# A change to a kernel

A Trainium2 kernel in raw Bass. Each change is traced through the code before it is run; then its result is given, and at the end why.

## The inputs

The reference program's inputs, by name, type and shape:

~~~text
L0_attn_x: float32 [32, 256, 128]
L0_attn_w_qkv: float32 [384, 128]
L0_attn_w_out: float32 [128, 128]
L0_attn_b_out: float32 [128]
L0_attn_random_features: float32 [64, 8]
L0_ffn_wqkv: float32 [2, 128, 1536]
L0_ffn_q_scale: float32 [2, 64]
L0_ffn_k_scale: float32 [2, 64]
L0_ffn_wo: float32 [2, 512, 128]
L0_ffn_ln_g: float32 [2, 128]
L0_ffn_ln_b: float32 [2, 128]
L0_ffn_w1: float32 [2, 128, 682]
L0_ffn_b1: float32 [2, 682]
L0_ffn_w2: float32 [2, 341, 128]
L0_ffn_b2: float32 [2, 128]
~~~

## The kernel

This version passes the check below. Parts that the changes do not touch are left out, as marked.

~~~python
from contextlib import ExitStack
import numpy as np
import concourse.bass as bass
from concourse import mybir
F32 = mybir.dt.float32
BF16 = mybir.dt.bfloat16
ALU = mybir.AluOpType
ACT = mybir.ActivationFunctionType
AX = mybir.AxisListType
P = 128
TPB = 2
ROWS = 257
HEADS_A, DIM_A, FEAT = 16, 8, 64
GH = 8
HEADS, DH, WIN = 8, 64, 64
UH = 4
EPS_LN, EPS_A = 1e-5, 1e-6
# ... lines 18 to 36 left out
    before = np.where(i > j, MASKED, 0.0)
# ... lines 38 to 55 left out
def build(nc, x, w_qkv, w_out, b_out, rf, wqkv, q_scale, k_scale, wo, ln_g, ln_b, w1, b1, w2, b2, out,
          upto=5):
    B, N, D = x.shape
    assert N == TPB * P and D == P
# ... lines 60 to 64 left out
    tabs_np = rotary_tables(N)
# ... lines 66 to 71 left out
    with ExitStack() as ctx:
# ... lines 73 to 76 left out
        x1_d = nc.dram_tensor("x1_d", [B, N, D], F32, kind="Internal").ap()
# ... lines 78 to 92 left out
        wT = sb("wT", [P, 4, P])
# ... lines 94 to 105 left out
        bank = [pairs[n // 2][:, 512 * (n % 2):512 * (n % 2) + 512] for n in range(8)]
# ... lines 107 to 134 left out
        def late_loads(sp, part):
            if not 0 <= part <= 2 * L:
                return
            if part == 0:
# ... lines 139 to 145 left out
            l = (part - 1) // 2
            if part % 2 == 1:
# ... lines 148 to 171 left out
        def setup_vector(dve):
            nc.vector.memset(zrow[:], 0.0).then_inc(set_id, 1)
            nc.vector.memset(kvb[:], 0.0).then_inc(set_done, 1)
            nc.vector.memset(vaug[:], 1.0).then_inc(set_done, 1)
# ... lines 176 to 180 left out
            for c in range(4):
                dve.wait_ge(set_ps, c + 1)
                nc.vector.tensor_copy(wT[:, c, :], bank[c][:, 0:P]).then_inc(set_done, 1)
            dve.wait_ge(set_ps, 5)
            nc.vector.tensor_tensor(rfa[:].rearrange("p (h f) -> p h f", f=FEAT),
                                    bank[4][:, 0:FEAT].unsqueeze(1).broadcast_to([P, 4, FEAT]),
                                    hones[:, P:P + 4].unsqueeze(2).broadcast_to([P, 4, FEAT]), ALU.mult
                                    ).then_inc(set_done, 1)
            dve.wait_ge(set_done, 2 + 1 + 5)
            nc.vector.tensor_tensor(rfx[:], rfa[:], rfn[:], ALU.add).then_inc(set_done, 1)
        N_SET = 2 + 1 + 6
        N_LATE = N_SET + 1 + 4 * L
        def setup_late(dve, part):
            if part == 0:
                dve.wait_ge(late_in, n_late[0])
                nc.vector.tensor_copy(masks[:], masks_f[:]).then_inc(set_done, 1)
            elif part in range(1, L + 1):
                l = part - 1
                for a in range(4):
                    s = scales[:, 2 * l + a // 2, a % 2, :].unsqueeze(1).broadcast_to([P, TPB, DH])
                    nc.vector.tensor_tensor(ltab[:, l, a], tabs[:, a], s, ALU.mult).then_inc(set_done, 1)
# ... lines 202 to 216 left out
        kvb = sb("kvb", [P, 2, 4, 2, 32])
        vaug = sb("vaug", [P, 2, TPB, GH, 2, 16])
        nrm = sb("nrm", [P, 2 * N])
# ... lines 220 to 229 left out
        a_xT = sa("a_xT", [P, 2, N])
        qkT = sa("qkT", [P, 2 * N])
        qkm = sa("qkm", [P, 2, 2 * N])
        xn2 = sa("xn2", [P, 2, 2, 2, N])
        a_sq = sa("a_sq", [P, 2 * N])
        kf = sa("kf", [P, TPB, 2 * GH * FEAT])
        qf = sa("qf", [P, GH, N])
        a_rd = sa("a_rd", [P, N])
        a_oT = sa("a_oT", [P, N])
        a_exp = sa("a_exp", [P, 1])
        a_y = sa("a_y", [P, TPB, D])
        xr = sa("xr", [P, 2, TPB, D])
        a_y2 = sa("a_y2", [P, TPB, D])
        a_rr = sa("a_rr", [P, N])
        a_kvT = sa("a_kvT", [P, N])
        a_st2, a_st3 = (sa(f"a_st{k}", [P, TPB, 6]) for k in (2, 3))
        a_mv2, a_mv3 = (sa(f"a_mv{k}", [P, TPB, 2]) for k in (2, 3))
        a_ve2, a_ve3, a_rs2, a_rs3 = (sa(k, [P, TPB]) for k in ("a_ve2", "a_ve3", "a_rs2", "a_rs3"))
        a_x1 = sa("a_x1", [P, 2, TPB, D])
        A = {k: sem("A_" + k) for k in (
            "x_in0", "x_in1", "st", "mv", "ve", "rs", "xn", "xT_ps", "xT", "qk_ps", "v_ps", "sq", "v", "ss_ps",
            "ss", "nrm", "qkm", "xn2", "kf_ps", "kf", "qf_ps", "qf", "kv_ps", "kv", "o_ps", "rd", "o", "oT_ps", "oT", "w_ps",
            "y", "xr_in0", "xr_in1", "kvT_ps", "kvT", "rs_xn", "mv2", "mv3", "st2", "ve2", "rs2", "yn", "x1", "st3", "ve3", "rs3", "yo", "out0", "out1")}
# ... lines 253 to 298 left out
        T = {k: sem("T_" + k) for k in (
            "h_in0", "h_in1", "y_in0", "y_in1", "ve0", "ve1", "hT_ps", "hT", "q_ps", "k_ps", "v_ps", "qs", "ks", "v",
            "ss", "ssm", "rr", "qm", "qrot", "km", "ka", "krot", "qT_ps", "qT", "kT_ps", "kT", "s_ps", "mx", "nb",
            "pe", "po", "le", "lo", "ne", "no", "pe_ps", "po_ps", "pTe", "pTo", "o_ps", "oT", "w_ps", "yn",
            "out0", "out1")}
        G = {k: sem("F_" + k) for k in (
            "in0", "in1", "y_in0", "y_in1", "x1_in0", "x1_in1", "st", "mv", "ve", "rs", "xn", "hT_ps", "hT", "g_ps", "a_ps", "g", "u", "yb", "w_ps", "yn",
            "st2", "mv2", "ve2", "rs2", "ln", "o", "out0", "out1")}
        def until(eng, s, v):
            if isinstance(v, int) and v <= 0:
                return
            eng.wait_ge(s, v)
        def apart(eng):
            eng.sem_inc(passed, 1)
        def inv_std(pool, ve, rs, mv, stats_ready, v, ve_sem, rs_sem):
            until(pool, stats_ready, v)
            apart(pool)
            nc.gpsimd.tensor_scalar(ve, mv, EPS_LN, None, ALU.add).then_inc(ve_sem, 1)
            pool.wait_ge(ve_sem, v)
            nc.gpsimd.tensor_tensor(rs, ve, half_neg[:, 0:ve.shape[-1]], ALU.pow).then_inc(rs_sem, 1)
        def stats(dve, src, st, mv, tiles, st_sem, v, mv_sem):
            for t in range(tiles):
                nc.vector.bn_stats(st[:, t, :], src[:, t, :]).then_inc(st_sem, 1)
            dve.wait_ge(st_sem, v)
            apart(dve)
            for t in range(tiles):
                i = nc.vector.bn_aggr(mv[:, t, :], st[:, t, :])
            i.then_inc(mv_sem, 1)
        def normal(dst, src, mv, rs, t):
            return nc.vector.tensor_scalar(dst[:, t, :], src[:, t, :], mv[:, t, 0:1], rs[:, t:t + 1],
                                           ALU.subtract, ALU.mult)
        class Stages:
            def __init__(self, i):
                def held(d):
                    return not isinstance(i, int) or 0 <= i - d < B
                self.load, self.pre, self.next, self.ahead = held(-4), held(-3), held(-2), held(-1)
                self.now, self.behind, self.tail, self.last = held(0), held(1), held(2), held(3)
        def steps(eng, step, between=None):
            def one(i, odd=True):
                step(i, Stages(i), odd=odd)
                if between and isinstance(i, int):
                    between(i)
            for i in range(-4, 6):
                one(i)
            with eng.Fori(6, B - 5, 2) as i:
                one(i, odd=False)
                one(i + 1, odd=True)
            for i in range(B - 4, B + 1):
                one(i)
        def par_of(i, odd):
            return i % 2 if isinstance(i, int) else int(odd)
        def a_sync(sp, i, on, odd=True, part=None):
            p = par_of(i, odd)
            if on.load and not (isinstance(i, int) and i < -2):
                until(sp, A["xn"], i + 3)
                sp.dma_start(xa[:, p], x[bass.ds(i + 4, 1)].rearrange("b (t p) d -> p (b t) d", p=P)
                             ).then_inc(A[f"x_in{p}"], 16)
            if on.behind and part in (None, 0):
                n = i - 1
                until(sp, A["x1"], n - 1)
                sp.dma_start(xr[:, 1 - p], x[bass.ds(n, 1)].rearrange("b (t p) d -> p (b t) d", p=P)
                             ).then_inc(A[f"xr_in{1 - p}"], 16)
            if on.last and part in (None, 1):
                n = i - 3
                sp.wait_ge(A["x1"], n + 1)
                sp.dma_start(x1_d[bass.ds(n, 1)].rearrange("b (t p) d -> p (b t) d", p=P), a_x1[:, 1 - p]
                             ).then_inc(A[f"out{1 - p}"], 16)
                sp.wait_ge(A["yo"], n + 1)
                sp.dma_start(y_d[0][bass.ds(n, 1), 1:ROWS, :].rearrange("b (t p) d -> p (b t) d", p=P),
                             a_yo[:, 1 - p]).then_inc(A[f"out{1 - p}"], 16)
        def a_pool(pool, i, on, odd=True, part=None):
            p = par_of(i, odd)
            k = i - 2
            n = i - 3
            if on.last and part in (None, 1):
                pool.wait_ge(A["yn"], n + 1)
                pool.wait_ge(A[f"xr_in{1 - p}"], 16 * half_count(n))
                until(pool, A[f"out{1 - p}"], 32 * (half_count(n) - 1))
                nc.gpsimd.tensor_tensor(a_x1[:, 1 - p], a_y2[:], xr[:, 1 - p], ALU.add).then_inc(A["x1"], 1)
            if on.tail and part in (None, 1):
                inv_std(pool, a_ve2[:], a_rs2[:], a_mv2[:, :, 1], A["mv2"], k + 1, A["ve2"], A["rs2"])
            if on.last and part in (None, 2):
                inv_std(pool, a_ve3[:], a_rs3[:], a_mv3[:, :, 1], A["mv3"], n + 1, A["ve3"], A["rs3"])
            if on.pre:
                inv_std(pool, a_ve[:], a_rs[:], a_mv[:, :, 1], A["mv"], i + 4, A["ve"], A["rs"])
            if on.ahead:
                pool.wait_ge(A["sq"], i + 2)
                until(pool, A["xn2"], 2 * i + 2)
                for a in range(2):
                    j = nc.gpsimd.tensor_tensor(qkm[:, a], qkT[:],
                                                hones[:, P + 4 + a:P + 5 + a].broadcast_to([P, 2 * N]), ALU.mult)
                j.then_inc(A["qkm"], 1)
            if on.last and part in (None, 2):
                pool.wait_ge(A["rs3"], n + 1)
                apart(pool)
                for t in range(TPB):
                    j = nc.gpsimd.tensor_scalar(a_yo[:, 1 - p, t, :], a_x1[:, 1 - p, t, :], a_mv3[:, t, 0:1],
                                                a_rs3[:, t:t + 1], ALU.subtract, ALU.mult)
                j.then_inc(A["yo"], 1)
        def a_act(act, i, on, odd=True):
            p = par_of(i, odd)
            n = i - 1
            if on.behind:
                act.wait_ge(A["qf_ps"], n + 1)
                until(act, A["o_ps"], n)
                for g in range(2):
                    nc.scalar.activation(qf[:, 4 * g:4 * g + 4].rearrange("p j n -> p (j n)"), psA[g], ACT.Exp
                                         ).then_inc(A["qf"], 1)
            if on.now:
# ... lines 408 to 419 stand in the diff
                until(act, A["kvT_ps"], i)
                for g in range(2):
                    nc.scalar.activation(kf[:, :, 512 * g:512 * g + 512].rearrange("p t (c n) -> p c t n", c=2),
                                         psA[g].rearrange("p (c t n) -> p c t n", c=2, t=TPB), ACT.Exp
                                         ).then_inc(A["kf"], 1)
            if on.ahead:
                act.wait_ge(A["qk_ps"], i + 2)
                nc.scalar.activation(a_sq[:], bank[4][:], ACT.Square)
                until(act, A["qkm"], i + 1)
                nc.scalar.copy(qkT[:], bank[4][:]).then_inc(A["sq"], 1)
            if on.next:
# ... lines 431 to 436 stand in the diff
            k = i - 2
            if on.behind:
                pe.wait_ge(A["kf"], 2 * n + 2)
                for a in range(2):
                    for c in range(4):
                        r = slice(32 * c, 32 * c + 32)
                        m = nc.tensor.matmul(bank[c][:, a * N:(a + 1) * N], rfx[r, a * P:(a + 1) * P],
                                             xn2[r, 1 - p, a, 0, :], start=True, stop=True)
                m.then_inc(A["qf_ps"], 1)
            if on.behind:
                pe.wait_ge(A["v"], n + 1)
                until(pe, A["kv"], n)
                for r in range(2):
                    for t in range(TPB):
                        for c in range(4):
                            j = 2 * c + r
                            m = nc.tensor.matmul(bank[5][32 * c:32 * c + 32, r * P:(r + 1) * P],
                                                 vaug[:, 1 - p, t, j].rearrange("p a e -> p (a e)"),
                                                 kf[:, t, j * P:(j + 1) * P],
                                                 start=(t == 0), stop=(t == TPB - 1))
                m.then_inc(A["kvT_ps"], 1)
            if on.now:
                pe.wait_ge(A["sq"], i + 1)
# ... lines 460 to 465 stand in the diff
                m.then_inc(A["w_ps"], 1)
            if on.behind:
                pe.wait_ge(A["kvT"], n + 1)
                for r in range(2):
# ... lines 470 to 488 stand in the diff
                    pe.wait_ge(A["xn2"], 2 * i + a + 1)
                    for t in range(TPB):
                        for c in range(4):
                            r = slice(32 * c, 32 * c + 32)
                            m = nc.tensor.matmul(bank[c][:, t * N + a * P:t * N + (a + 1) * P],
# ... lines 494 to 512 stand in the diff
                for t in range(TPB):
                    m = nc.tensor.transpose(bank[6][:, t * P:(t + 1) * P], a_xn[:, t, :], ident[:])
                m.then_inc(A["xT_ps"], 1)
        def a_dve(dve, i, on, odd=True, part=None):
            p = par_of(i, odd)
# ... lines 518 to 531 stand in the diff
                nc.vector.tensor_copy(a_kvT[:], bank[5][:, 0:N]).then_inc(A["kvT"], 1)
            if on.last and part in (None, 1):
                dve.wait_ge(A["rs2"], l + 1)
                until(dve, A["x1"], l)
                for t in range(TPB):
                    j = normal(a_y2, a_y, a_mv2, a_rs2, t)
                j.then_inc(A["yn"], 1)
            if on.tail and part in (None, 1):
                dve.wait_ge(A["w_ps"], k + 1)
                if on.last:
                    dve.wait_ge(A["yn"], l + 1)
                nc.vector.tensor_tensor(a_y[:], bank[7][:, 0:N].rearrange("p (t d) -> p t d", d=D),
                                        bout[:].unsqueeze(1).broadcast_to([P, TPB, D]), ALU.add).then_inc(A["y"], 1)
            if on.behind:
                dve.wait_ge(A["kv_ps"], n + 1)
                until(dve, A["o_ps"], n)
                kv = bank[5][:, N:N + 32 * GH].rearrange("p (r c a h e) -> p c r a h e", c=4, r=2, a=2, h=2)
                for h in range(2):
                    for r in range(2):
                        j = nc.vector.tensor_copy(
                            kvb[64 * h:64 * h + 64, :, :, r, 16 * r + 8 * h:16 * r + 8 * h + 8],
                            kv[64 * h:64 * h + 64, :, r, :, h, :].rearrange("p c a e -> p a c e"))
                j.then_inc(A["kv"], 1)
            if on.now:
                dve.wait_ge(A["nrm"], i + 1)
                dve.wait_ge(A["qkm"], i + 1)
                until(dve, A["qf_ps"], i - 1)
                for a in range(2):
# ... lines 560 to 565 stand in the diff
                for t in range(TPB):
                    j = normal(a_xn, xa[:, p], a_mv, a_rs, t)
                    if t == TPB - 1:
# ... lines 569 to 582 stand in the diff
                stats(dve, xa[:, 1 - p], a_st, a_mv, TPB, A["st"], 2 * (i + 4), A["mv"])
        def half_count(n):
            return n // 2 + 1
        class Tile:
            def __init__(self, l, i, p, s, lag):
                back, self.t = divmod(s - lag, 2)
                self.end = 2 * B * (l + 1)
                self.b = i + back
                self.live = not isinstance(i, int) or 0 <= self.b < B
                self.p = (p + back) % 2
                self.n = l * B + self.b
                self.x = 2 * self.n + self.t
                self.l = l
        def swapped(on, src, dst, l, a, t):
            s4 = src.rearrange("p (h c d) -> p h c d", c=2, d=DH // 2)[:, :, ::-1, :]
            d4 = dst.rearrange("p (h c d) -> p h c d", c=2, d=DH // 2)
            sin = ltab[:, l, a + 1, t, :].rearrange("p (c d) -> p c d", c=2).unsqueeze(1).broadcast_to(
                [P, HEADS, 2, DH // 2])
            return on.tensor_tensor(d4, s4, sin, ALU.mult)
        def straight(on, src, dst, l, a, t):
            cos = ltab[:, l, a, t, :].unsqueeze(1).broadcast_to([P, HEADS, DH])
            return on.tensor_tensor(dst.rearrange("p (h d) -> p h d", d=DH), src.rearrange("p (h d) -> p h d", d=DH),
                                    cos, ALU.mult)
        def passed_tile(eng, s, X, d):
            v = X.x + d + 1
            until(eng, s, min(v, X.end) if isinstance(v, int) else v)
        def t_sync(sp, l, i, p):
            def stored(b):
                if l == 0:
                    sp.wait_ge(A[f"out{b % 2}"], 32 * half_count(b))
                else:
                    m = b // 2
                    sp.wait_ge(G[f"out{m % 2}"], 32 * (M // 2) * (l - 1) + 32 * half_count(m))
            def load_h(b, q):
                n = l * B + b
                if isinstance(b, int) and b < 2:
                    stored(b)
                until(sp, T["hT_ps"], 2 * n - 2)
                for c, row in ((0, 1), (1, 0)):
                    sp.dma_start(hs[:, q, :, 64 * c:64 * c + 64],
                                 y_d[2 * l][bass.ds(b, 1), row:row + N, 64 * c:64 * c + 64].rearrange(
                                     "b (t p) d -> p (b t) d", p=P)).then_inc(T[f"h_in{q}"], 16)
            def load_y(b, q):
                until(sp, T["yn"], 2 * (l * B + b) - 2)
                sp.dma_start(yt[:, q], y_d[2 * l][bass.ds(b, 1), 1:ROWS, :].rearrange(
                    "b (t p) d -> p (b t) d", p=P)).then_inc(T[f"y_in{q}"], 16)
            def store(b, q):
                sp.wait_ge(T["yn"], 2 * (l * B + b) + 2)
                sp.dma_start(y_d[2 * l + 1][bass.ds(b, 1), 1:ROWS, :].rearrange("b (t p) d -> p (b t) d", p=P),
                             yn[:, q]).then_inc(T[f"out{q}"], 16)
            def early_values(X):
                if not X.live:
                    return
                sp.wait_ge(T["v"], X.x + 1)
                apart(sp)
                until(sp, T["o_ps"], 2 * X.n - 2)
                r = 64 * (1 - X.t)
                sp.dma_start(ve[r:r + 64, X.p], vt[r:r + 64, X.p, X.t]).then_inc(T[f"ve{X.p}"], 16)
            def held(b):
                return not isinstance(i, int) or 0 <= b < B
            if held(i + 1):
                load_h(i + 1, 1 - p)
            early_values(Tile(l, i, p, 0, 2))
            early_values(Tile(l, i, p, 1, 2))
            if held(i):
                load_y(i, p)
            if held(i - 2):
                store(i - 2, p)
        def t_pool(pool, l, i, p, s):
            def power(X):
                if not X.live:
                    return
                r = 2 * X.p + X.t
                pool.wait_ge(T["ss"], X.x + 1)
                apart(pool)
                nc.gpsimd.tensor_scalar(ss[:, r, :], ss[:, r, :], 1e-24, None, ALU.max).then_inc(T["ssm"], 1)
                pool.wait_ge(T["ssm"], X.x + 1)
                until(pool, T["po"], X.x - 3)
                nc.gpsimd.tensor_tensor(rr[:, r, :], ss[:, r, :], half_neg[:], ALU.pow).then_inc(T["rr"], 1)
            def norm_k(X):
# ... lines 663 to 667 left out
                nc.gpsimd.tensor_tensor(krot[:, X.t, :].rearrange("p (h d) -> p h d", d=DH),
                                        ka[:, X.t, :].rearrange("p (h d) -> p h d", d=DH),
                                        rr[:, 2 * X.p + X.t, HEADS:].unsqueeze(2).broadcast_to([P, HEADS, DH]),
                                        ALU.mult).then_inc(T["krot"], 1)
            def share(X, e):
# ... lines 673 to 675 left out
                nc.gpsimd.tensor_tensor(pr[:, e], pr[:, e], rl[:, e].unsqueeze(2).broadcast_to([P, UH, P]), ALU.mult
# ... lines 677 to 689 left out
        def t_act(act, l, i, p, s):
# ... lines 691 to 696 left out
            def turned_h(X):
# ... lines 698 to 700 left out
                until(act, T["v_ps"], X.x - 1)
                nc.scalar.copy(hT[:, X.t, :], bank[5][:, 0:P]).then_inc(T["hT"], 1)
            def values(X):
                if not X.live:
                    return
                act.wait_ge(T["v_ps"], X.x + 1)
                until(act, T["o_ps"], X.x - 2)
                nc.scalar.copy(vt[:, X.p, X.t].rearrange("p h d -> p (h d)"), v_bank(X)[:]).then_inc(T["v"], 1)
            def weighed(X):
                if not X.live:
                    return
                act.wait_ge(T["o_ps"], X.x + 1)
                until(act, T["w_ps"], X.x - 1)
                nc.scalar.copy(oT[:, X.t].rearrange("p j n -> p (j n)"), bank[4][:]).then_inc(T["oT"], 1)
            def turned_odd(X):
# ... lines 716 to 718 left out
                until(act, T["o_ps"], X.x)
                nc.scalar.copy(pT[:, 1].rearrange("p j n -> p (j n)"), bank[3][:]).then_inc(T["pTo"], 1)
# ... lines 721 to 726 left out
            def turned_even(X):
# ... lines 728 to 730 left out
                until(act, T["o_ps"], X.x)
                nc.scalar.copy(pT[:, 0].rearrange("p j n -> p (j n)"), bank[2][:]).then_inc(T["pTe"], 1)
# ... lines 733 to 743 left out
            def turned_k(X):
# ... lines 745 to 748 left out
                nc.scalar.copy(kT[:, X.p, :, 1 - X.t, :], bank[3][:].rearrange("p (j n) -> p j n", n=P)
# ... lines 750 to 760 left out
        def t_dve(dve, l, i, p, s):
            def inverse(X, e):
# ... lines 763 to 766 left out
                nc.vector.reciprocal(rl[:, e], ls[:, e]).then_inc(T[("le", "lo")[e]], 1)
            def sums(X):
# ... lines 769 to 773 left out
                nc.vector.tensor_reduce(ss[:, 2 * X.p + X.t, :], sq[:].rearrange("p (h d) -> p h d", d=DH), AX.X,
                                        ALU.add).then_inc(T["ss"], 1)
# ... lines 776 to 782 left out
            def add_k(X):
# ... lines 784 to 787 left out
                nc.vector.tensor_tensor(ka[:, X.t, :], m1k[:], m2k[:], ALU.add).then_inc(T["ka"], 1)
            def add_q(X):
# ... lines 790 to 793 left out
                nc.vector.tensor_tensor(qrot[:, X.t, :], m1q[:], m2q[:], ALU.add).then_inc(T["qrot"], 1)
            def minus_peak(X):
# ... lines 796 to 799 left out
                nc.vector.scalar_tensor_tensor(
                    out=nb[:, X.t].rearrange("p (e j) -> p e j", e=2), in0=mx[:].rearrange("p (e j) -> p e j", e=2),
                    scalar=-1.0, in1=rr[:, 2 * X.p + X.t, 0:HEADS].rearrange("p (j e) -> p e j", e=2),
                    op0=ALU.mult, op1=ALU.mult).then_inc(T["nb"], 1)
# ... lines 804 to 822 left out
            def residual(X):
# ... lines 824 to 828 left out
                dve.wait_ge(T["w_ps"], X.x + 1)
                nc.vector.tensor_tensor(yn[:, X.p, X.t, :], yt[:, X.p, X.t, :], bank[5][:, 0:D], ALU.add
# ... lines 831 to 847 left out
        def t_pe(pe, l, i, p, s):
# ... lines 849 to 852 left out
            def project_v(X):
# ... lines 854 to 861 left out
                nc.tensor.matmul(v_bank(X)[:], hT[:, X.t, :], wqkv_s[:, l, 2 * INNER:],
                                 start=True, stop=True).then_inc(T["v_ps"], 1)
# ... lines 864 to 932 left out
            def out_project(X):
# ... lines 934 to 942 left out
                m.then_inc(T["w_ps"], 1)
            def weigh(X):
# ... lines 945 to 959 left out
                m.then_inc(T["o_ps"], 1)
# ... lines 961 to 977 left out
        def t_slots(eng, slot, ahead, behind):
            for k in range(8):
                ahead(k)
# ... lines 981 to 984 left out
            for k in range(2 * B - 4, 2 * B + 4):
                slot(k // 2, k // 2 % 2, k % 2)
                behind(k - 2 * B)
# ... lines 988 to 990 left out
        def f_sync(sp, l, i, odd=False):
# ... lines 992 to 996 left out
            for k in range(2):
                b = 2 * i + k
                tt = slice(TPB * k, TPB * k + TPB)
                for c, row in ((0, 1), (1, 0)):
                    sp.dma_start(f_h[:, p, tt, 64 * c:64 * c + 64],
                                 y_d[2 * l + 1][bass.ds(b, 1), row:row + N, 64 * c:64 * c + 64].rearrange(
# ... lines 1003 to 1043 left out
        def f_pool_bias(pool, l, i, odd=False):
# ... lines 1045 to 1048 left out
            nc.gpsimd.tensor_tensor(f_yb[:, p], f_y[:, p], b2_s[:, l, :].unsqueeze(1).broadcast_to([P, FT, D]),
                                    ALU.add).then_inc(G["yb"], 1)
        def f_pool_end(pool, l, i, odd=False):
            if l == L - 1:
                p = par_of(i, odd)
                inv_std(pool, f_ve2[:], f_rs2[:], f_mv2[:, :, 1], G["mv2"], i + 1, G["ve2"], G["rs2"])
# ... lines 1055 to 1057 left out
                nc.gpsimd.tensor_tensor(f_o[:, p], f_ln[:], f_x1[:, p], ALU.add).then_inc(G["o"], 1)
# ... lines 1059 to 1066 left out
        def f_dve_stats(dve, l, i, odd=False):
# ... lines 1068 to 1071 left out
            stats(dve, f_h[:, p], f_st, f_mv, FT, G["st"], FT * (m + 1), G["mv"])
# ... lines 1073 to 1080 left out
        def f_dve_turned(dve, l, i, odd=False):
# ... lines 1082 to 1085 left out
            nc.vector.tensor_scalar(f_hT[:, p, :], bank[0][:], lngb[:, l, 0:1], lngb[:, l, 1:2], ALU.mult, ALU.add
                                    ).then_inc(G["hT"], 1)
        def f_dve_gate(dve, l, i, chunks, odd=False):
            p = par_of(i, odd)
            m = l * M + i
            until(dve, G["w_ps"], m - 1)
            for c in chunks:
# ... lines 1093 to 1095 left out
                nc.vector.scalar_tensor_tensor(out=f_u[0:w, p, c, :], in0=bank[A_BANK[c]][0:w, :],
                                               scalar=b1_s[0:w, l, 0, c:c + 1], in1=f_g[0:w, c, :],
                                               op0=ALU.add, op1=ALU.mult).then_inc(G["u"], 1)
        def f_dve_out(dve, l, i, odd=False):
# ... lines 1100 to 1102 left out
            dve.wait_ge(G["w_ps"], m + 1)
# ... lines 1104 to 1107 left out
            nc.vector.tensor_tensor(f_yn[:, p].rearrange("p t d -> p (t d)"), f_yb[:, p].rearrange("p t d -> p (t d)"),
                                    bank[6 + p][:], ALU.add).then_inc(G["yn"], 1)
            if l == L - 1:
                dve.wait_ge(G["yn"], m + 1)
                until(dve, G["rs2"], i)
                stats(dve, f_yn[:, p], f_st2, f_mv2, FT, G["st2"], FT * (i + 1), G["mv2"])
        def f_dve_last(dve, l, i, odd=False):
            if l == L - 1:
                p = par_of(i, odd)
                dve.wait_ge(G["rs2"], i + 1)
# ... lines 1118 to 1143 left out
        def f_pe_down(pe, l, i, odd=False):
# ... lines 1145 to 1152 left out
            j.then_inc(G["w_ps"], 1)
# ... lines 1154 to 1166 left out
        def seam(eng, l, a_end, f_end):
            def ahead(k):
# ... lines 1169 to 1172 left out
            return ahead
        A1, A2 = Stages(B + 1), Stages(B + 2)
        @block.sync
        def _(sp):
# ... lines 1177 to 1184 left out
            def a_end(k):
                if k == 1:
                    a_sync(sp, B, Stages(B), odd=False, part=1)
# ... lines 1188 to 1197 left out
            def behind(l):
# ... lines 1199 to 1208 left out
            steps(sp, lambda i, on, **k: a_sync(sp, i, on, part=0 if isinstance(i, int) and i == B else None, **k),
                  lambda i: late_loads(sp, i))
            sp.wait_ge(zero_out, 16 * 2 * L)
            for l in range(L):
                t_sync(sp, l, -1, 1)
                t_slots(sp, slot(l), seam(sp, l, a_end, f_end), behind(l))
# ... lines 1215 to 1219 left out
        def _(pool):
# ... lines 1221 to 1225 left out
            def a_end(k):
                if k in (1, 2):
                    a_pool(pool, B + 1, A1, odd=True, part=k)
                if k in (2, 3):
                    a_pool(pool, B + 2, A2, odd=False, part=k - 1)
            def f_end(l):
                f_step(parts(l), M, False)
            def behind(l):
# ... lines 1234 to 1241 left out
            for l in range(L):
                t_slots(pool, slot(l), seam(pool, l, a_end, f_end), behind(l))
# ... lines 1244 to 1258 left out
        def _(dve):
# ... lines 1260 to 1267 left out
            def a_end(k):
                if k < 3:
                    a_dve(dve, B + 1, A1, odd=True, part=k)
                if k in (2, 3):
                    a_dve(dve, B + 2, A2, odd=False, part=k - 1)
            def f_end(l):
                f_step(parts(l), M, False)
            def behind(l):
# ... lines 1276 to 1283 left out
            for l in range(L):
                t_slots(dve, slot(l), seam(dve, l, a_end, f_end), behind(l))
# ... lines 1286 to 1288 left out
        def _(pe):
# ... lines 1290 to 1299 left out
            def behind(l):
# ... lines 1301 to 1308 left out
            for l in range(L):
                t_slots(pe, slot(l), seam(pe, l, a_end, f_end), behind(l))
# ... lines 1311 to 1331 left out
~~~

## The check

Each version is built for the chip and then run in the instruction-level simulator with its race detector on. The run must end, and the outputs must be finite and agree with the reference within bounds. A version can fail by a data race, a semaphore race, a deadlock, NaN or inf, wrong values, a read of memory that it has not written, or a refusal by the build. The simulator fills memory that was never written with NaN and refuses most reads of bytes that still belong to an earlier tile. The race detector takes semaphore waits and drains, with what follows from them, as order. Queue order serves between TensorE's matmuls and transposes, except in the row-tile case below; on another engine it does not order a compute instruction's write after an earlier compute instruction's read, whatever the distance. It also counts as data races, when nothing orders them, two engines on one PSUM bank and 32-partition quadrant, reads included; two matmuls from different row tiles of one tiling mode into one bank and quadrant; and two Pool instructions in which different Q7 cores both read or both write the same 16 partitions, the cores being counted from each operand's start partition. A wait on an engine's compute instruction covers its earlier compute instructions. Most reads of SBUF or PSUM bytes last written under another tensor's name are refused, padding included.

## Change 1, to the kernel above

~~~diff
--- before.py
+++ after.py
@@ -408,12 +408,6 @@
                 act.wait_ge(A["ss_ps"], i + 1)
                 until(act, A["xn2"], 2 * i)
                 nc.scalar.activation(nrm[:], bank[4][:], ACT.Sqrt).then_inc(A["nrm"], 1)
-                act.wait_ge(A["v_ps"], i + 1)
-                until(act, A["kvT_ps"], i - 1)
-                for t in range(TPB):
-                    e = nc.scalar.copy(vaug[:, p, t, :, 0, :],
-                                       bank[7][:, N + t * P:N + (t + 1) * P].rearrange("p (j e) -> p j e", e=16))
-                e.then_inc(A["v"], 1)
             if on.now:
                 nc.scalar.activation(a_exp[:], half_neg[:, 0:1], ACT.Exp)
                 act.wait_ge(A["kf_ps"], i + 1)
@@ -431,6 +425,13 @@
                 act.wait_ge(A["xT_ps"], i + 3)
                 until(act, A["v_ps"], i + 1)
                 nc.scalar.copy(a_xT[:, p], bank[6][:, 0:N]).then_inc(A["xT"], 1)
+            if on.now:
+                act.wait_ge(A["v_ps"], i + 1)
+                until(act, A["kvT_ps"], i - 1)
+                for t in range(TPB):
+                    e = nc.scalar.copy(vaug[:, p, t, :, 0, :],
+                                       bank[7][:, N + t * P:N + (t + 1) * P].rearrange("p (j e) -> p j e", e=16))
+                e.then_inc(A["v"], 1)
         def a_pe(pe, i, on, odd=True):
             p = par_of(i, odd)
             n = i - 1
@@ -460,6 +461,8 @@
                 nc.tensor.matmul(bank[4][:], hones[:, 0:P], a_sq[:], start=True, stop=True).then_inc(A["ss_ps"], 1)
             if on.tail:
                 pe.wait_ge(A["o"], k + 1)
+                if on.behind:
+                    pe.wait_ge(A["v"], n + 1)
                 for t in range(TPB):
                     m = nc.tensor.matmul(bank[7][:, t * P:(t + 1) * P], a_oT[:, t * P:(t + 1) * P],
                                          wT[:, 3, :], start=True, stop=True)
@@ -470,19 +473,17 @@
                     m = nc.tensor.transpose(bank[5][:, N + r * P:N + (r + 1) * P], a_kvT[:, r * P:(r + 1) * P],
                                             ident[:])
                 m.then_inc(A["kv_ps"], 1)
-            if on.now:
+            if on.behind:
+                pe.wait_ge(A["kv"], n + 1)
+                pe.wait_ge(A["qf"], 2 * n + 2)
                 if on.tail:
                     pe.wait_ge(A["y"], k + 1)
-                for t in range(TPB):
-                    m = nc.tensor.matmul(bank[7][:, N + t * P:N + (t + 1) * P], a_xT[:, p, t * P:(t + 1) * P],
-                                         wT[:, 2, :], start=True, stop=True)
-                m.then_inc(A["v_ps"], 1)
-            if on.ahead:
-                pe.wait_ge(A["xT"], i + 2)
-                until(pe, A["nrm"], i + 1)
-                for c in range(2):
-                    m = nc.tensor.matmul(bank[4][:, c * N:(c + 1) * N], wT[:, c, :], a_xT[:, 1 - p], start=True, stop=True)
-                m.then_inc(A["qk_ps"], 1)
+                for a in range(2):
+                    for r in range(2):
+                        for c in range(4):
+                            m = nc.tensor.matmul(bank[7][32 * c:32 * c + 32, a * N:(a + 1) * N], kvb[:, a, c, r, :],
+                                                 qf[:, 2 * c + r, :], start=(r == 0), stop=(r == 1))
+                m.then_inc(A["o_ps"], 1)
             if on.now:
                 until(pe, A["qf"], 2 * i)
                 for a in range(2):
@@ -494,19 +495,19 @@
                                                  xn2[r, p, a, 1, t * P:(t + 1) * P], rfx[r, a * P:(a + 1) * P],
                                                  start=True, stop=True)
                 m.then_inc(A["kf_ps"], 1)
-            if on.behind:
-                pe.wait_ge(A["kv"], n + 1)
-                pe.wait_ge(A["qf"], 2 * n + 2)
-                if on.now:
-                    pe.wait_ge(A["v"], i + 1)
-                if on.tail:
-                    pe.wait_ge(A["y"], k + 1)
-                for a in range(2):
-                    for r in range(2):
-                        for c in range(4):
-                            m = nc.tensor.matmul(bank[7][32 * c:32 * c + 32, a * N:(a + 1) * N], kvb[:, a, c, r, :],
-                                                 qf[:, 2 * c + r, :], start=(r == 0), stop=(r == 1))
-                m.then_inc(A["o_ps"], 1)
+            if on.ahead:
+                pe.wait_ge(A["xT"], i + 2)
+                until(pe, A["nrm"], i + 1)
+                for c in range(2):
+                    m = nc.tensor.matmul(bank[4][:, c * N:(c + 1) * N], wT[:, c, :], a_xT[:, 1 - p], start=True, stop=True)
+                m.then_inc(A["qk_ps"], 1)
+            if on.now:
+                if on.behind:
+                    pe.wait_ge(A["o"], n + 1)
+                for t in range(TPB):
+                    m = nc.tensor.matmul(bank[7][:, N + t * P:N + (t + 1) * P], a_xT[:, p, t * P:(t + 1) * P],
+                                         wT[:, 2, :], start=True, stop=True)
+                m.then_inc(A["v_ps"], 1)
             if on.next:
                 pe.wait_ge(A["rs_xn"], i + 3)
                 until(pe, A["xT"], i + 2)
@@ -518,14 +519,6 @@
             n = i - 1
             k = i - 2
             l = i - 3
-            if on.tail and part in (None, 0):
-                dve.wait_ge(A["o_ps"], k + 1)
-                nc.vector.tensor_scalar(a_rd[:], bank[7][:, N:2 * N], EPS_A, None, ALU.add).then_inc(A["rd"], 1)
-                dve.wait_ge(A["rd"], 2 * k + 1)
-                nc.vector.reciprocal(a_rr[:], a_rd[:]).then_inc(A["rd"], 1)
-                dve.wait_ge(A["rd"], 2 * k + 2)
-                until(dve, A["w_ps"], k)
-                nc.vector.tensor_tensor(a_oT[:], bank[7][:, 0:N], a_rr[:], ALU.mult).then_inc(A["o"], 1)
             if on.behind:
                 dve.wait_ge(A["kvT_ps"], n + 1)
                 until(dve, A["kv_ps"], n)
@@ -560,6 +553,22 @@
                     nc.vector.scalar_tensor_tensor(out=xn2[:, p, a].rearrange("p q n -> p (q n)"), in0=nrm[:],
                                                    scalar=hones[:, P + 5 - a:P + 6 - a], in1=qkm[:, a],
                                                    op0=ALU.mult, op1=ALU.add).then_inc(A["xn2"], 1)
+            if on.behind:
+                dve.wait_ge(A["o_ps"], n + 1)
+                nc.vector.tensor_scalar(a_rd[:], bank[7][:, N:2 * N], EPS_A, None, ALU.add).then_inc(A["rd"], 1)
+                dve.wait_ge(A["rd"], 2 * n + 1)
+                nc.vector.reciprocal(a_rr[:], a_rd[:]).then_inc(A["rd"], 1)
+                dve.wait_ge(A["rd"], 2 * n + 2)
+                until(dve, A["w_ps"], n)
+                nc.vector.tensor_tensor(a_oT[:], bank[7][:, 0:N], a_rr[:], ALU.mult).then_inc(A["o"], 1)
+            if on.tail and part in (None, 1):
+                dve.wait_ge(A["y"], k + 1)
+                until(dve, A["rs2"], k)
+                stats(dve, a_y, a_st2, a_mv2, TPB, A["st2"], 2 * (k + 1), A["mv2"])
+            if on.last and part in (None, 2):
+                dve.wait_ge(A["x1"], l + 1)
+                until(dve, A["yo"], l)
+                stats(dve, a_x1[:, 1 - p], a_st3, a_mv3, TPB, A["st3"], 2 * (l + 1), A["mv3"])
             if on.next:
                 dve.wait_ge(A["rs"], i + 3)
                 until(dve, A["xT_ps"], i + 2)
@@ -569,14 +578,6 @@
                         j.then_inc(A["rs_xn"], 1)
                 dve.wait_ge(A["rs_xn"], i + 3)
                 dve.sem_inc(A["xn"], 1)
-            if on.tail and part in (None, 1):
-                dve.wait_ge(A["y"], k + 1)
-                until(dve, A["rs2"], k)
-                stats(dve, a_y, a_st2, a_mv2, TPB, A["st2"], 2 * (k + 1), A["mv2"])
-            if on.last and part in (None, 2):
-                dve.wait_ge(A["x1"], l + 1)
-                until(dve, A["yo"], l)
-                stats(dve, a_x1[:, 1 - p], a_st3, a_mv3, TPB, A["st3"], 2 * (l + 1), A["mv3"])
             if on.pre:
                 dve.wait_ge(A[f"x_in{1 - p}"], 16 * half_count(i + 3))
                 until(dve, A["rs"], i + 3)
~~~

### Trace

1. The hunks, in the diff's order.
 - a_act, first hunk: the `v` copy (bank 7 upper half into `vaug[:, p]`, increments `A["v"]`) leaves the spot after the `nrm` Sqrt.
 - a_act, second hunk: the same copy returns at the end of the step, after the `xT` copy.
 - a_pe, tail: `w_ps` (writes bank 7 lower half) gains a wait on `A["v"]` >= n+1 if `on.behind`.
 - a_pe: the `v_ps` and `qk_ps` groups leave their place after the kv transposes. The `o_ps` group (bank 7, both halves) moves there, without its wait on `A["v"]` >= i+1.
 - a_pe: after `kf_ps` come `qk_ps` (bank 4), then `v_ps` (bank 7 upper half) with a new wait on `A["o"]` >= n+1 in place of `A["y"]`.
 - a_dve: the `rd`/`o` block moves from tail (k = i-2), part 0, to behind (n = i-1), after `xn2`. It has no part filter now.
 - a_dve: the `st2` and `st3` stats move ahead of the `a_xn` normalisation.

2. The PE order in step i is now: qf_ps(n), kvT_ps(n), ss_ps(i), w_ps(k), kv_ps(n), o_ps(n), kf_ps(i), qk_ps(i+1), v_ps(i), xT_ps(i+2). The ACT order is: qf(n), nrm(i), kf(i), a_sq/qkT(i+1), xT(i+2), v(i). The DVE order is: kvT(n), yn(l), y(k), kv(n), xn2(i), rd/o(n), st2(k), st3(l), xn(i+2), stats(i+4).

3. Does the start-up proceed? At i=-2 `on.next` holds: DVE makes xn(0), PE transposes xT_ps(0), and ACT waits `A["xT_ps"]` >= 1 and writes xT(0); `until(act, A["v_ps"], -1)` returns. At i=-1, PE's qk_ps(0) waits `A["xT"]` >= 1 and `until(pe, A["nrm"], 0)` returns. xT_ps(1) then waits rs_xn >= 2 and `A["xT"]` >= 1. ACT needs `A["qk_ps"]` >= 1, then xT(1) with `until(act, A["v_ps"], 0)`, no wait. All of this moves.

4. At i=0 ACT runs nrm(0), kf(0), sq(1), xT(2), v(0). xT(2) contains `until(act, A["v_ps"], i + 1)` = 1. PE emits v_ps(0) before xT_ps(2); before it, PE needs kf_ps(0) (xn2(0)) and qk_ps(1) (`A["xT"]` >= 2, done at i=-1; `A["nrm"]` >= 1). Its `A["o"]` wait is skipped as `on.behind` is false at i=0. v_ps(0) goes, xT_ps(2) waits xn(2) from DVE, and ACT completes xT(2) and v(0). No cycle at i=0.

5. At i=1, n=0, the new order is followed engine by engine. PE: qf_ps(0) needs `A["kf"]` >= 2; kvT_ps(0) needs `A["v"]` >= 1, which is ACT's last item of step 0; ss_ps(1) needs `A["sq"]` >= 2, met in ACT step 0. kv_ps(0) needs kvT(0) from DVE, then o_ps(0) needs `A["kv"]` >= 1 and `A["qf"]` >= 2. ACT's first item in step 1 is qf(0), waiting qf_ps >= 1 and `until(act, A["o_ps"], 0)`. DVE's kv(0) waits kv_ps >= 1 and `until(dve, A["o_ps"], 0)`. So o_ps(0) proceeds. kf_ps(1) needs `until(pe, A["qf"], 2)` and xn2(1). DVE's xn2(1) waits nrm >= 2 and qkm >= 2 and `A["qf_ps"]` >= 0. ACT's nrm(1) waits ss_ps >= 2 and xn2 >= 2. Pool's qkm(1) belongs to Pool step 0 and needs sq >= 2 and xn2 >= 2. All of these precede it.

6. Then DVE's o(0) needs o_ps >= 1, rd >= 1, 2; `until(dve, A["w_ps"], 0)` returns. qk_ps(2) needs xT >= 3 (ACT step 0) and nrm >= 2. v_ps(1) needs `A["o"]` >= 1. ACT: kf(1) waits kf_ps >= 2 and `until(act, A["kvT_ps"], 1)`, met by PE early in step 1; sq(2) waits qk_ps >= 3 and `until(act, A["qkm"], 2)`; xT(3) waits v_ps >= 2 and xT_ps >= 4; v(1) waits v_ps >= 2 and kvT_ps >= 0. xT_ps(3) waits rs_xn >= 4 from DVE after o(0). No cycle at i=1.

7. At i=2, k=0: w_ps(0) waits `A["o"]` >= 1 (DVE step 1) and `A["v"]` >= 2 (ACT, end of step 1). kvT_ps(1) has already waited on `A["v"]` >= 2, so this adds nothing new. DVE's y(0) waits w_ps >= 1, but before it DVE does kvT(1), needing kvT_ps(1), earlier on PE than w_ps. PE's kv_ps(1) waits kvT(1), which DVE issues before y(0). o_ps(1) waits kv >= 2, qf >= 4 and `A["y"]` >= 1. DVE order kvT(1), y(0), kv(1): y(0) needs w_ps(0), issued on PE before kv_ps(1). o(1) on DVE waits o_ps >= 2 and `until(dve, A["w_ps"], 1)`, met.

8. Middle trips add the Pool. DVE step i: yn(l) waits `A["rs2"]` >= l+1 and `A["x1"]` >= l. rs2(l) comes from Pool in step i-1 (its k is l), from mv2(l) in DVE step i-1, now before xn and after xn2. Pool step i: x1(l) waits yn >= l+1 (DVE step i); then inv_std 2 for k waits mv2 >= k+1, which is DVE's st2(k) in step i, after xn2(i) and o(n). Does xn2(i) need Pool work behind that? xn2(i) needs qkm >= i+1, produced by Pool step i-1 `on.ahead`, after inv_std 2, 3 and pre of step i-1. So no same-step loop on qkm.

9. Pool step i-1's qkm needs rs3(l'), where inv_std 3 waits mv3 from DVE step i-1; that DVE block waits `A["x1"]` >= l'+1, from the first Pool item of step i-1, which needs yn(l') from DVE step i-1's early part. inv_std `pre` waits mv >= i+4, the last DVE block of step i. In DVE step i, xn(i+2) waits `A["rs"]` >= i+3, from Pool step i-1's pre. stats(i+4) has `until(dve, A["rs"], i + 3)`, the same. Pool's pre in step i therefore follows DVE's whole step i, as it does with the stats before it. Does anything in DVE step i wait on qkm(i+1) of Pool step i? No: xn2(i) and ACT's qkT copy both wait for `A["qkm"]` >= i + 1, already from Pool step i-1. That closes.

10. Bank 7 order matters next. Upper half [N:2N): v_ps(i) is written at the end of PE step i, read by ACT v(i), then o_ps(i) in step i+1 overwrites it. o_ps(i) no longer waits on `A["v"]`, but kvT_ps(i), earlier in the same PE step, waited `A["v"]` >= n+1, so PE is past that value. o_ps(n) also waits y >= k+1, the DVE reader of the lower half w_ps(k).

11. o_ps(n) is read by DVE at rd(n) and o(n); v_ps(i) waits `A["o"]` >= n+1 = i, which follows both reads. w_ps(k) in step i writes the lower half: previous reader o(n-1 = k) has `A["o"]` >= k+1. The bank's other open access is ACT v(n), closed by the new `A["v"]` >= n+1. After v_ps(i), the ACT read v(i) and any DVE access to bank 7: DVE's next is y(k') in step i+1, behind w_ps, which waited on `A["v"]` >= i+1. And during v(i)'s read, the DVE reads rd/o(n) are before v_ps(i) by the `A["o"]` wait. DVE y(k) against v_ps(i): o_ps(n) waited y >= k+1. Bank 7 is clean in the steady state.

12. Bank 7 at the edges: at i=B, `on.now` is false, so no v_ps; o_ps(B-1) runs; w_ps(B-2) waits `A["v"]` >= B, available. At i=B+1, tail only: w_ps(B-1) waits `A["o"]` >= B. `on.behind` is false there, so the v wait is skipped, and no v_ps(B+1) exists. In the printed PE code nothing else touches bank 7 then, and later T-phase uses stand in lines left out; their waits on A semaphores cannot be seen, but y(B-1) remains the last A access to bank 7, as before.

13. Does DVE's o at i=B still occur? `on.behind` at i=B gives n=B-1, so o(B-1) is in the main loop's last trip. At B+1, `a_dve(dve, B + 1, A1, ...)` with Stages(B+1) has behind false; o was tail part 0 and now is not issued there, so there is no repeat. a_rd, a_rr and a_oT are A buffers; the A/T overlap of `sa` names is unseen. Moving them earlier only shortens their use.

14. Bank 4: qk_ps(i+1) writes it; nrm(i) read ss_ps(i). `until(pe, A["nrm"], i + 1)` holds it. ss_ps(i) waits `A["sq"]` >= i+1, covering ACT's reads of qk(i). Unchanged. Banks 0-3 (psA): qf_ps(n) waits kf >= 2n+2; kf_ps(i) waits `A["qf"]` >= 2i. Unchanged. Bank 6: xT_ps(i+2) waits `A["xT"]` >= i+2. Bank 5: kvT_ps(n) writes the lower half, waiting `A["kv"]` >= n, and kv_ps(n) the upper after kvT(n) is read; unchanged.

15. a_xT: xT(i+2) writes `a_xT[:, p]` while v_ps(i) reads `a_xT[:, p]`; `until(act, A["v_ps"], i + 1)` covers v_ps(i), and qk_ps(i) earlier on PE. qk_ps(i+1) reads `a_xT[:, 1 - p]`, written by xT(i+1) in the prior step. Closed.

16. vaug: v(i) writes parity p; the reader kvT_ps(i-2) of that parity is covered by `until(act, A["kvT_ps"], i - 1)`. kvb: DVE kv(n) waits `A["o_ps"]` >= n. qf: ACT qf(n) waits `A["o_ps"]` >= n. Closed. kf(i) waits kvT_ps >= i. Closed.

17. a_oT: o(n) overwrites what w_ps(n-1) reads; `until(dve, A["w_ps"], n)` covers n of them, met earlier in PE step i. a_rd: rd(n) first instruction writes a_rd after the previous reciprocal read it, on DVE. The order of that write after the read is needed by a wait: `dve.wait_ge(A["rd"], 2 * n + 2)` of the previous n covers that reciprocal. a_rr: the reciprocal of n writes a_rr while o(n-1) read it. o_ps(n)'s bank 7 writes follow PE's wait in v_ps(i-1) on `A["o"]` >= i-1 = n, and rd(n) waited o_ps >= n+1, so o(n-1)'s read is ordered before. Closed, also by w_ps's wait on o.

18. a_y: y(k) writes it; st2(k) reads; y's prior readers: st2(k-1), then yn(l) with `dve.wait_ge(A["yn"], l + 1)`, l = k-1. rs2(l) implies mv2(l), so the stats read is ordered. The st2 block waits `A["y"]` >= k+1. a_mv2 written by st2(k) against yn(l)'s read of a_mv2: y(k) waited `A["yn"]` >= l+1 on DVE earlier. Only the part split at the end can break this. a_mv3 for st3(l) against Pool's yo(l-1): `until(dve, A["yo"], l)` stands. Does a DVE wait on yo(l-1) now loop? yo(l-1) is the end of Pool step i-1, needing pre(i-1), i.e. mv >= i+3 from DVE step i-1. It precedes. But x1(l) comes from Pool step i, which follows yo(l-1) anyhow.

19. xn before the stats: Pool `on.last` x1(l) waits `xr_in`, loaded by sync in step l+1 = i-2, after `until(sp, A["x1"], n - 1)`. Sync's xa load at step i waits `A["xn"]` >= i+3, and DVE's `A["xn"]` now comes after st3(l), which waits x1(l), which needs xr(l) and out(l-2). Sync order in step i: load x(i+4), waiting xn(i+2) of DVE step i; then xr(n = i-1), then x1 stores of l = i-3. Now DVE step i's xn(i+2) needs x1(l = i-3). x1(i-3) needs xr(i-3), issued in sync step i-2, and `A["out"]` for 32*(half_count(i-3)-1), the store of i-5, issued in sync step i-2. Sync steps through i-1 wait on at most xn(i+1), DVE step i-1, and on yo(i-4), Pool step i-1. Is yo(i-4) free of sync step i? Pool step i-1's pre needs mv(i+3) = stats of x(i+2+1), `x_in` loaded in sync step i-1. That load waited xn(i+1) from DVE step i-1 before its stats. No loop.

20. Concretely at i=3, l=0: DVE st3(0) waits `A["x1"]` >= 1; Pool step 3 x1(0) waits yn >= 1 (DVE step 3, early), xr_in0 >= 16 (sync step 1: x1 >= -1), no out. Pool reached step 3 after step 2's pre, mv >= 6, from DVE step 2's last block on x(5), sync load in step 1 after xn >= 4 (DVE step 1). Pool step 2 also waits mv2 >= 1 from DVE st2(0), step 2. All reachable. PE's xT_ps(5) waits rs_xn >= 6, later. Fine.

21. At i=4 the dependence of PE step 4 on xn: qk_ps(5) waits xT >= 6, ACT step 3. xT(5) in ACT step 3 comes after v_ps(3), which needs o(2) in DVE step 3, before st3(0). None of these waits back on Pool step 3's tail; its qkm(4) is used in step 4. Closed.

22. The tail calls: a_dve at B+1 parts 0, 1, 2, with B+2 parts 1, 2 at k=2, 3. At k=1 of B+1: yn(B-2), y(B-1), st2(B-1). At k=2: st3(B-2), then B+2's part 1: yn(B-1). These keep their part filters and relative order; the unfiltered blocks are false at Stages(B+1) (`now`, `behind`, `next`, `pre`). Part 0 at k=0 is now empty, harmless in the printed code. The T-phase side is left out: T waits on bank 7 or a_oT reuse rest on those lines.

23. Semaphore counts: rd gets 2 per n, waited as 2n+1, 2n+2; o, v, o_ps once per batch; inside `Fori` the values are expressions in i with n = i-1 live throughout. New waits `A["v"]` and `A["o"]` are PE waits on a single incrementing engine each. No ambiguity appears.

24. ACT tables: v's copy after the Square and Copy group is in no new order of meaning. Operands are unchanged. `kv` wait in o_ps remains. Values: o(n) uses bank 7 [N:2N) as denominator and [0:N) as numerator, both from o_ps(n), before w_ps(n) and v_ps(i) overwrite. Correct.

25. Weighing: no printed line gives a cycle or an unordered pair. The riskiest new access is v_ps(i) writing bank 7 while DVE still reads o_ps(n) there, closed by `pe.wait_ge(A["o"], n + 1)`; the counterpart, o_ps over the unread v, is closed by kvT_ps's `pe.wait_ge(A["v"], n + 1)`. The remaining risk lies in the unseen seam. The forecast is that the version passes.

Verdict before the run: it passes the check (chance of passing: 80 in 100).

### Result

The version passed the check.

## Why change 1 passed

A near version failed with a data race:

~~~text
RaceCondition: Single-core race (core 0)
WRITE(a_xT) without proper synchronization with prior op READ(a_xT) which is PE instruction #33, but this WRITE is only synchronized with PE instructions through #32.
Prior Instruction I-6964 :  PE Matmult out=[dt.float32@banks6_set+768:[[1024, 128], [1, 128]]] in=[dt.float32@wT_set+256:[[512, 128], [1, 128]], dt.float32@a_xT_set:[[512, 128], [1, 128]]] start_tensor_calc=True stop_tensor_calc=True tile_size=(128, 128) tile_position=(0, 0) 
Current Instruction I-2323 : ACT TensorCopy wait:S[A_xT_ps]>=3 out=[dt.float32@a_xT_set:[[512, 128], [1, 256]]] in=[dt.float32@banks6_set:[[1024, 128], [1, 256]]]  update:S[A_xT]++1
~~~

From that version to this one:

~~~diff
--- before.py
+++ after.py
@@ -424,5 +424,5 @@
             if on.next:
                 act.wait_ge(A["xT_ps"], i + 3)
-                until(act, A["v_ps"], i)
+                until(act, A["v_ps"], i + 1)
                 nc.scalar.copy(a_xT[:, p], bank[6][:, 0:N]).then_inc(A["xT"], 1)
             if on.now:
@@ -462,5 +462,6 @@
             if on.tail:
                 pe.wait_ge(A["o"], k + 1)
-                pe.wait_ge(A["v"], k + 2) if on.behind else None
+                if on.behind:
+                    pe.wait_ge(A["v"], n + 1)
                 for t in range(TPB):
                     m = nc.tensor.matmul(bank[7][:, t * P:(t + 1) * P], a_oT[:, t * P:(t + 1) * P],
@@ -501,10 +502,4 @@
                     m = nc.tensor.matmul(bank[4][:, c * N:(c + 1) * N], wT[:, c, :], a_xT[:, 1 - p], start=True, stop=True)
                 m.then_inc(A["qk_ps"], 1)
-            if on.next:
-                pe.wait_ge(A["rs_xn"], i + 3)
-                until(pe, A["xT"], i + 2)
-                for t in range(TPB):
-                    m = nc.tensor.transpose(bank[6][:, t * P:(t + 1) * P], a_xn[:, t, :], ident[:])
-                m.then_inc(A["xT_ps"], 1)
             if on.now:
                 if on.behind:
@@ -514,4 +509,10 @@
                                          wT[:, 2, :], start=True, stop=True)
                 m.then_inc(A["v_ps"], 1)
+            if on.next:
+                pe.wait_ge(A["rs_xn"], i + 3)
+                until(pe, A["xT"], i + 2)
+                for t in range(TPB):
+                    m = nc.tensor.transpose(bank[6][:, t * P:(t + 1) * P], a_xn[:, t, :], ident[:])
+                m.then_inc(A["xT_ps"], 1)
         def a_dve(dve, i, on, odd=True, part=None):
             p = par_of(i, odd)
~~~

The tight place is `a_xT[:, p]`: ACT's xT(i+2) overwrites what PE's v_ps(i) reads. Here PE issues v_ps(i) before xT_ps(i+2), and ACT waits `until(act, A["v_ps"], i + 1)`, which counts v_ps(i).

In the near version the transposes stood before v_ps(i), and the ACT wait asked only for `A["v_ps"]` >= i, that is, batches up to i-1. The message fits i=0: the writer waits `S[A_xT_ps]>=3`. The racing read is the matmul from `a_xT_set` with `wT_set+256`, which is `wT[:, 2, :]`, into `banks6_set+768`. That is bank 7 plus 256, so it is v_ps(0) with t=0. The wait covers PE through #32; the read is #33.

The deciding rule comes from the check: a wait on an engine's compute instruction covers its earlier compute instructions, not later ones. The kernel before the change had both the v_ps-first order and the `i + 1` wait. The passing version keeps both, and each reaches v_ps(i); restoring one alone was not run.

On bank 7, `pe.wait_ge(A["o"], n + 1)` before v_ps(i) keeps it behind DVE's reads. `pe.wait_ge(A["v"], n + 1)` before kvT_ps(n) keeps o_ps(n) behind ACT's copy.

On a chip. No chip run of this version is shown, and a pass in the simulator leaves that open.

The trace in hindsight. Step 15 decided the near version's hazard, and steps 10 and 11 closed bank 7.

Steps 2 and 9 are false in "stats(i+4)": the block waits `half_count(i + 3)`, so it handles x(i+3); i+4 is the count on `A["mv"]`.

Step 19 is false in "stats of x(i+2+1), `x_in` loaded in sync step i-1" and "waited xn(i+1) from DVE step i-1". `A["mv"]` >= i+3 ends with x(i+2), loaded in sync step i-2 after xn(i) from DVE step i-2. The true dependence is earlier, so no loop still holds; step 20's numbers for i=3 are right.

Step 13 is false in "only shortens their use" as to `a_oT`: o(n) now writes it in step n+1 instead of n+2, while w_ps(n) still reads it in step n+2, so its value is held longer. Step 17's wait on `A["w_ps"]` covers this.

Steps 12, 13 and 22 rested partly on left-out lines. The pass settles those doubts for the simulator only.

To carry over. When matmul groups are reordered on the PE queue, check for each consumer that overwrites a matmul's operand that its waited count includes that matmul, or that the instruction it waits on is issued after it.
